# A change to a kernel

A Trainium2 kernel in raw Bass. Each change is traced through the code before it is run; then its result is given, and at the end why.

## The inputs

The reference program's inputs, by name, type and shape:

~~~text
x: float32 [3125, 256]
src: int32 [50000]
dst: int32 [50000]
edge_weight: float32 [50000]
L0_gnn_weight: float32 [256, 256]
L0_ffn_gate_w: float32 [256, 16]
L0_ffn_gate_b: float32 [16]
L0_ffn_w1: float32 [16, 256, 512]
L0_ffn_b1: float32 [16, 512]
L0_ffn_w2: float32 [16, 512, 256]
L0_ffn_b2: float32 [16, 256]
L0_ffn_gamma: float32 [256]
L0_ffn_beta: float32 [256]
L1_gnn_weight: float32 [512, 256]
L1_gnn_bias: float32 [256]
L1_ffn_Wg: float32 [256, 8]
L1_ffn_bg: float32 [8]
L1_ffn_W1: float32 [8, 256, 512]
L1_ffn_b1: float32 [8, 512]
L1_ffn_W2: float32 [8, 512, 256]
L1_ffn_b2: float32 [8, 256]
L2_gnn_Wq: float32 [2, 256, 256]
L2_gnn_Wk: float32 [2, 256, 256]
L2_gnn_Wv: float32 [2, 256, 256]
L2_gnn_Wo: float32 [2, 256, 256]
L2_gnn_ln_g: float32 [2, 256]
L2_gnn_ln_b: float32 [2, 256]
L2_gnn_w1: float32 [256, 1024]
L2_gnn_b1: float32 [1024]
L2_gnn_w2: float32 [1024, 256]
L2_gnn_b2: float32 [256]
L2_ffn_gate_w: float32 [256, 8]
L2_ffn_gate_b: float32 [8]
L2_ffn_W1: float32 [8, 256, 512]
L2_ffn_b1: float32 [8, 512]
L2_ffn_W2: float32 [8, 512, 256]
L2_ffn_b2: float32 [8, 256]
L3_gnn_W_in: float32 [256, 256]
L3_gnn_b_in: float32 [256]
L3_gnn_W1: float32 [3, 256, 256]
L3_gnn_b1: float32 [3, 256]
L3_gnn_g1: float32 [3, 256]
L3_gnn_be1: float32 [3, 256]
L3_gnn_W2: float32 [3, 256, 256]
L3_gnn_b2: float32 [3, 256]
L3_gnn_g_out: float32 [3, 256]
L3_gnn_b_out: float32 [3, 256]
L3_ffn_router_w: float32 [32, 256]
L3_ffn_router_b: float32 [32]
L3_ffn_W1: float32 [32, 256, 64]
L3_ffn_b1: float32 [32, 64]
L3_ffn_W2: float32 [32, 64, 256]
L3_ffn_b2: float32 [32, 256]
~~~

## The kernel

This version passes the check below. Parts that the changes do not touch are left out, as marked.

~~~python
import concourse.bass as bass
from concourse import mybir
from contextlib import ExitStack, contextmanager
FP = mybir.dt.float32
BF = mybir.dt.bfloat16
I32 = mybir.dt.int32
U32 = mybir.dt.uint32
ALU = mybir.AluOpType
ACT = mybir.ActivationFunctionType
AX = mybir.AxisListType
P = 128
D = 256
KD = D // P
NODES = 3125
NT = (NODES + P - 1) // P
NPAD = NT * P
LAST = NODES - (NT - 1) * P
EDGES = 50000
COLS = -(-EDGES // (P * 8)) * 8
# ... lines 20 to 22 left out
EU = 16
# ... lines 24 to 26 left out
CHUNKS = -(-((P * COLS + NT * (P - 1)) // P) // EU) * EU
SPAN_S = 2 * P
NS = -(-NPAD // SPAN_S)
BINS = NS * NT
STRIP = NT * SPAN_S
PAIR = 2 * NT
PAIRS = -(-NS // 2)
PIECES = -(-((P * COLS + BINS * (P - 1)) // P) // 8) * 8
HEADS = 8
DH = D // HEADS
EPS = 1e-5
BIG = float(2.0 ** 99)
SPARE = 1 + 2 * NPAD
BLOCKS = P // HEADS
WAVES = CHUNKS // BLOCKS
SPAN = WAVES * P
# ... lines 43 to 48 stand in the diff
    for i in range(unroll):
        step(i, i, 0)
    if n // unroll > 1:
        with eng.Fori(1, n // unroll) as k:
# ... lines 53 to 61 left out
def wait_staged(pool, sem, count, passed):
# ... lines 63 to 66 left out
    def link(ins):
        n[0] += 1
        ins.then_inc(sem, 1)
        eng.wait_ge(sem, n[0])
    return link
class Stage:
    def __init__(self, nc, stack):
        self.nc, self.stack, self.sems = nc, stack, []
    def sem(self, name):
        self.sems.append(self.nc.alloc_semaphore(f"{name}_{self.nc.next_id()}"))
        return self.sems[-1]
    def sb(self, name, shape, dt=FP):
        return self.stack.enter_context(self.nc.sbuf_tensor(f"{name}_{self.nc.next_id()}", shape, dt))
# ... lines 80 to 82 left out
        st = Stage(nc, stack)
# ... lines 84 to 89 left out
        self.chunks = Chunks(st)
        self.idx = st.sb(name + "_idx", [P, CHUNKS], I32)
        self.pay = st.sb(name + "_pay", [P, CHUNKS * 3])
class Routing:
    def __init__(self, st, picks, experts, weighted):
        self.chunks = token_chunks(picks, experts)
        self.bin = st.sb("bin", [1, self.chunks], I32)
        self.idx = st.sb("idx", [P, self.chunks], I32)
        self.home = st.sb("home", [P, self.chunks], I32)
# ... lines 99 to 106 stand in the diff
        self.ident = st.sb("ident", [P, P])
        self.ident_bf = st.sb("ident_bf", [P, P], BF)
        self.ones = st.sb("ones", [P, P])
        self.before = st.sb("before", [P, P])
        self.banks = st.stack.enter_context(nc.psum_tensor("banks", [P, 8 * 512], FP))
        self.ps = [self.banks[:, i * 512:(i + 1) * 512] for i in range(8)]
        self.table = nc.dram_tensor("table", (NPAD, D), FP, kind="Internal").ap()
        self.pairs = nc.dram_tensor("pairs", (NPAD, 2 * D), FP, kind="Internal").ap()
        self.spill = nc.dram_tensor("spill", (CHUNKS // GS, P, GS * D), FP, kind="Internal").ap()
# ... lines 116 to 122 stand in the diff
        self.piece_end = st.sb("piece_end", [1, PAIR * PAIRS], I32)
def tile_of(buf, t, width=D):
    return buf[:, bass.ds(t * width, width)]
def tile_rows(table, t):
    return table[bass.ds(t * P, P), :]
def make_constants(nc, K):
    with stage(nc) as st:
        ii = st.sb("ii", [P, PIECES], I32)
        made, ready, chain = st.sem("made"), st.sem("ready"), st.sem("chain")
        with nc.Block() as block:
            @block.gpsimd
            def _(pool):
                nc.gpsimd.iota(ii[:, :], pattern=[[1, PIECES]], base=0, channel_multiplier=0).then_inc(made, 1)
                nc.gpsimd.memset(K.ident[:, :], 0.0).then_inc(chain, 1)
# ... lines 137 to 147 left out
def load_nodes(nc, K, x, beside):
    with stage(nc) as st:
        zeroed, loaded = st.sem("zeroed"), st.sem("loaded")
# ... lines 151 to 175 left out
    G, rc, base = (st.sb(x, [parts, bins]) for x in ("G", "rc", "base"))
# ... lines 177 to 179 left out
            st.sb("past", [bins, slots]))
# ... lines 181 to 184 left out
def bin_starts(nc, K, dve, link, total, cols, bufs, rows, counted):
    S, G, rc, ci, ni, nf, ce, start, base = bufs
    V = nc.vector
# ... lines 188 to 201 left out
def chunk_bins(nc, K, dve, link, ce, ends, past, compared, chunk_bin):
# ... lines 203 to 214 left out
def place(nc, K, total, picks, parts, bins, cols, slots, chunk_bin):
    with stage(nc) as st:
        S = st.sb("S", [parts, bins * cols])
        T = st.sb("T", [parts, bins * cols]) if len(picks) > 1 else S
        st_bufs, base, ce, ends, past = start_buffers(st, S, parts, bins, slots)
        pos = st.sb("pos", [parts, cols])
        posi = st.sb("posi", [parts, cols], I32)
        lane = st.sb("lane", [parts, cols], I32)
        chunk = st.sb("chunk", [parts, cols], I32)
        S3 = S[:, :].rearrange("p (b c) -> p b c", c=cols)
        T3 = T[:, :].rearrange("p (b c) -> p b c", c=cols)
        chain, rows, counted = st.sem("chain"), st.sem("rows_counted"), st.sem("all_counted")
        compared = [st.sem("compared"), st.sem("binned")]
        with nc.Block() as block:
            @block.tensor
            def _(pe):
                pe.wait_ge(rows, 1)
                count_products(nc, K, st_bufs, parts, bins).then_inc(counted, 1)
                count_bins(nc, K, pe, past, compared)
            @block.vector
            def _(dve):
                link = linker(dve, chain)
                V = nc.vector
                bin_starts(nc, K, dve, link, total, cols, st_bufs, rows, counted)
                link(V.tensor_scalar(base[:, :], base[:, :], -1.0, None, ALU.add))
                for mask, lanes, chunks in picks:
                    m3 = mask.rearrange("p (b c) -> p b c", c=cols)
                    for b in range(bins):
                        last = V.scalar_tensor_tensor(T3[:, b, :], S3[:, b, :], base[:, b:b + 1], m3[:, b, :],
                                                      ALU.add, ALU.mult)
                    link(last)
                    link(V.tensor_reduce(pos[:, :], T3.rearrange("p b c -> p c b"), AX.X, ALU.add))
                    link(V.tensor_copy(posi[:, :], pos[:, :]))
                    V.tensor_scalar(lane[:, :], posi[:, :], P - 1, None, ALU.bitwise_and)
                    link(V.tensor_scalar(chunk[:, :], posi[:, :], 7, None, ALU.logical_shift_right))
                    V.tensor_copy(lanes, lane[:, :])
                    link(V.tensor_copy(chunks, chunk[:, :]))
                chunk_bins(nc, K, dve, link, ce, ends, past, compared, chunk_bin)
class Scatter:
    def __init__(self, nc, st, table, row, pay):
        self.nc, self.table, self.row, self.pay, self.words = nc, table, row, pay, table.shape[1]
        self.landed = [st.sem(f"landed{h}") for h in range(4)]
        self.next, self.sent = 0, [0] * 4
    def columns(self, pool, count, ready=None):
        W = self.words
# ... lines 260 to 275 left out
    n, chunks = lane.shape[1], home.shape[1]
# ... lines 277 to 280 left out
        at = st.sb("at", [P, n, chunks])
        row, second, own, spare = (st.sb(x, [P, chunks]) for x in ("row", "second", "own", "spare"))
        own_i = st.sb("own_i", [P, chunks], I32)
        chain, numbered = st.sem("chain"), st.sem("numbered")
        made, placed, done = (st.sem(x) for x in ("made", "placed", "done"))
# ... lines 286 to 320 left out
class Digits:
    def __init__(self, nc, K, st, L):
        self.L, self.J = L, P // L
        self.same, self.prior, self.less = (st.sb(x, [P, P]) for x in ("same", "prior", "less"))
        self.late = st.sb("late", [P, 4, P], BF)
        self.one = st.sb("one", [P, L])
    def fill(self, nc, K, link):
        V, L, J = nc.vector, self.L, self.J
        three = lambda x: x[:, :].rearrange("p (j l) -> p j l", l=L)
# ... lines 330 to 335 left out
class PieceStarts:
    def __init__(self, st, N):
        self.ci, self.ni = (st.sb(x, [P, N], I32) for x in ("ci", "ni"))
        self.nf, self.upto, self.sums, self.ends = (st.sb(x, [P, N]) for x in ("nf", "upto", "sums", "ends"))
        self.summed, self.lowered = st.sem("summed"), st.sem("lowered")
    def tensor(self, nc, K, pe, digits):
        L, N = digits.L, self.nf.shape[1]
# ... lines 343 to 347 left out
        V = nc.vector
# ... lines 349 to 361 left out
        self.all, self.pair = st.sb("all", [P, N]), st.sb("pair", [P, NT])
        self.sums = st.sb("sums", [P, N])
# ... lines 364 to 373 left out
        V = nc.vector
# ... lines 375 to 390 left out
def rank(nc, K, digits, low, high, N, starts, row, slots, beside):
# ... lines 392 to 398 left out
    digit_iota, nought = K.ps[7][:, 0:WIDEST], K.ps[7][:, WIDEST:WIDEST + 1]
    fills = -(-NB // BF5)
    with stage(nc) as st:
# ... lines 402 to 404 left out
        counts = places[:, :, :, :].rearrange("p b d n -> p (b d n)")[:, 0:N * NB]
# ... lines 406 to 448 left out
            S = st2.sb("S", [P, N * NB])
# ... lines 450 to 503 left out
        with stage(nc) as st3:
# ... lines 505 to 510 left out
                st3.sem(x) for x in ("turned", "copied", "paired", "masked", "muted", "looked", "picked", "reduced", "chain",
                                     "ready"))
# ... lines 513 to 515 left out
            with nc.Block() as block:
# ... lines 517 to 520 left out
                def _(pe):
                    for i in range(UNITS + 2):
# ... lines 523 to 543 left out
                        if 0 <= i - 2 < UNITS:
# ... lines 545 to 548 left out
                            for u in range(UNIT):
                                b, h = divmod(u, J)
                                bank = K.ps[6 + h][:, b * 2 * N:(b + 1) * 2 * N]
# ... lines 552 to 607 left out
def number_pieces(nc, K, ends, beside):
    half = PIECES // 2
    with stage(nc) as st:
        past = st.sb("past", [PAIR, PAIRS, PIECES], BF)
# ... lines 612 to 614 left out
        compared, summed, chain, ended, moved = (st.sem(x) for x in ("compared", "summed", "chain", "ended", "moved"))
        with nc.Block() as block:
# ... lines 617 to 635 left out
            def _(dve):
                link = linker(dve, chain)
                V = nc.vector
                V.tensor_scalar(end_i[:, :], ends[0:PAIR, :], 1.0, None, ALU.add).then_inc(ended, 1)
# ... lines 640 to 647 left out
                link(last)
                link(V.tensor_copy(K.piece_bin[:, :], bins[:, :]))
def number_chunks(nc, K, ends, beside):
# ... lines 651 to 657 stand in the diff
        with nc.Block() as block:
            @block.gpsimd
            def _(pool):
                beside(pool)
            @block.sync
            def _(sp):
                sp.wait_ge(numbered, 1)
                sp.dma_start(K.chunk_table, to.all[:, :]).then_inc(kept, 16)
                sp.wait_ge(kept, 16)
# ... lines 667 to 670 left out
            def _(dve):
                link = linker(dve, chain)
                link(nc.vector.memset(fresh[:, :], 1.0))
                chunk_bins(nc, K, dve, link, ends, flat, past, compared, to.bin)
# ... lines 675 to 682 stand in the diff
class Rows:
    def __init__(self, st, name):
        self.pay = st.sb(name + "_pay", [P, COLS * 3])
        self.row = st.sb(name + "_row", [P, COLS], I32)
LOW = 64
HIGH = NPAD // LOW
def load_keys(nc, K, src, dst, weight, of_bin, of_node, bins, nodes, digits):
    with stage(nc) as st:
# ... lines 691 to 695 left out
        tables = ((K.bin_table, (-1.0, -1.0, 0.0)), (K.dst_table, (0.0, -1.0, -1.0)))
# ... lines 697 to 746 left out
def read_table(nc, table, out, chunk_table=None, chunks=None):
# ... lines 748 to 756 left out
def place_edges(nc, K, src, dst, weight, bins, nodes, scatter):
# ... lines 758 to 762 left out
    with stage(nc) as st:
# ... lines 764 to 766 left out
        pieces, chunks = PieceStarts(st, PAIRS), NodeStarts(st, HIGH)
# ... lines 768 to 791 left out
def build_adjacency(nc, K):
    QUADS = PIECES // 4
    RQ = 3
# ... lines 795 to 798 left out
        zeros = st.sb("zeros", [P, 512])
        lanes = st.sb("lanes", [P, RQ, 4, P])
        spans = st.sb("spans", [P, RQ, 4, SPAN_S])
        strips = st.sb("strips", [P, HELD * SPAN_S])
        cleared, placed, summed, evacuated, copied = (
            st.sem(x) for x in ("cleared", "placed", "summed", "evacuated", "copied"))
        stored = [st.sem(f"stored{h}") for h in range(2)]
        banks = -(-(BINS + 1) // 2)
# ... lines 807 to 875 left out
class Ring:
    R, SLICE = 5, 5
    def __init__(self, nc, K, st):
        self.K, self.slices, self.groups = K, NT // self.SLICE, -(-NS // 2)
# ... lines 880 to 894 left out
def spmm(nc, K, x, out, ring, beside=None):
    R, SLICE, GROUPS, slices = ring.R, ring.SLICE, ring.groups, ring.slices
    with stage(nc) as st:
        used, kept = st.sem("used"), st.sem("kept")
# ... lines 899 to 945 left out
def layer_norm(nc, K, src, dst, affine=None, residual=False, beside=None, ahead=None, landed=None):
# ... lines 947 to 954 left out
        passed = [st.sem(f"passed{m}") for m in range(2)]
# ... lines 956 to 1008 left out
def dense(nc, K, sources, weights, bias, outs, norm=None, ahead=None):
    width = sum(o[0] for o in outs)
    nsrc = len(sources)
    tables = [o for o in outs if o[1] in ("table", "both")]
# ... lines 1013 to 1021 left out
        staged, turned, copied, summed, written = (st.sem(n) for n in ("staged", "turned", "copied", "summed", "written"))
# ... lines 1023 to 1030 left out
        stat, chain, var_ok, root, scaled, normed, kept = (
            st.sem(x) for x in ("stat", "chain", "var_ok", "root", "scaled", "normed", "kept"))
# ... lines 1033 to 1052 left out
                        tab, src = (target, ring[:, j, n, 0:wd]) if kind == "table" else (target[1], tile_of(target[0], t, wd))
# ... lines 1054 to 1154 left out
                            to = ring[:, j, n, 0:wd] if kind == "table" else tile_of(target if kind == "sb" else target[0], t, wd)
# ... lines 1156 to 1171 left out
        loaded, tilted, copied, summed, written = (st.sem(x) for x in ("loaded", "tilted", "copied", "summed", "written"))
# ... lines 1173 to 1234 left out
        self.experts, self.hid, _ = w2.shape
# ... lines 1236 to 1246 left out
    experts, _, hid = w1.shape
# ... lines 1248 to 1251 left out
    R = 4
    LAG = 5
# ... lines 1254 to 1257 left out
        rows = st.sb("rows", [P, R, D])
# ... lines 1259 to 1262 left out
        gathered = [st.sem(f"gathered{j}") for j in range(R)]
        stored = [st.sem(f"stored{j}") for j in range(R)]
        spread, cleared = st.sem("spread"), st.sem("cleared")
        biased, turned, copied, hidden, acted, summed, written = (
            st.sem(x) for x in ("biased", "turned", "copied", "hidden", "acted", "summed", "written"))
# ... lines 1268 to 1370 left out
def combine(nc, K, picks, weights, first, dst, relu=False):
    G = 5
    with stage(nc) as st:
        rows = st.sb("rows", [P, 2 * picks, G, D])
# ... lines 1375 to 1406 left out
def route(nc, K, r, gate, experts, picks, mode, ahead):
    gate_w, gate_b = gate
    with stage(nc) as big:
# ... lines 1410 to 1412 left out
        lane, chunk = big.sb("lane", [P, picks * NT]), big.sb("chunk", [P, picks * NT])
# ... lines 1414 to 1417 left out
        with stage(nc) as st:
            top = st.sb("top", [P, NT * 8])
            at = st.sb("at", [P, NT * 8], U32)
# ... lines 1421 to 1423 left out
            chain, asked, answered, numbered = (st.sem(x) for x in ("chain", "asked", "answered", "numbered"))
# ... lines 1425 to 1477 left out
        part = [slice(p * NT, (p + 1) * NT) for p in range(picks)]
# ... lines 1479 to 1481 left out
def moe(nc, K, gate, w1, b1, w2, b2, picks, mode, func, relu_out=False, after=None):
    experts = w1.shape[0]
    with stage(nc) as st:
# ... lines 1485 to 1490 left out
        else:
            combine(nc, K, picks, r.weights, K.xn, K.agg)
            layer_norm(nc, K, K.agg, K.agg, affine=after, residual=True)
def one_hot(nc, edges, K, hot, i):
# ... lines 1495 to 1512 stand in the diff
        vals = st.sb("vals", [P, VALS, GS * D])
        hot = st.sb("hot", [P, HOTS, GS, P])
        hotT = st.sb("hotT", [P, 2, GS * P])
        prod = st.sb("prod", [P, 2, GS * D])
        msg = [buf[:, 0:GS * W].rearrange("p (q d) -> p q d", d=DH + 1) for buf in K.spare]
        scores = st.sb("scores", [P, 2, P])
# ... lines 1519 to 1525 stand in the diff
        after = st.sb("after", [HEADS, B + 1])
        past = st.sb("past", [HEADS, 2, B])
# ... lines 1528 to 1550 stand in the diff
                gather_rows(nc, pool, edges, K.pairs, rows, idxr, gathered, staged, passed, product, spilled, GS)
            @block.sync
            def _(sp):
                n = RING // GS
                for i in range(S + BEHIND):
                    if i < S:
                        j = i % n
                        sp.wait_ge(gathered[j], 16 * GS * (i // n + 1))
                        sp.dma_start(K.spill[i, :, :].rearrange("p (c d) -> p c d", d=D),
                                     rows[:, GS * j:GS * (j + 1), D:2 * D]).then_inc(spilled[j], 16)
                    g = i - BEHIND
                    if g >= 0:
                        sp.wait_ge(spilled[g % n], 16 * (g // n + 1))
                        if g >= VALS:
                            sp.wait_ge(weighed, g - VALS + 1)
                        sp.dma_start(vals[:, g % VALS, :], K.spill[g, :, :]).then_inc(loaded[g % VALS], 16)
            @block.vector
# ... lines 1568 to 1580 stand in the diff
                                    ALU.mult).then_inc(weighed, 1)
                def peaks_of_rows(v):
                    dve.wait_ge(flipped, v + 1)
                    V.tensor_tensor_scan(peak[:, 0:P], G.reset[:, v, 0:P], flat, -BIG, ALU.add, ALU.max)
                    link(V.tensor_tensor_scan(peak[:, P:2 * P][:, ::-1], G.reset[:, v, 1:P + 1][:, ::-1], flat[:, ::-1],
                                              -BIG, ALU.add, ALU.max))
                    V.tensor_tensor(ends[:, :, :], G.of_block[:, :].unsqueeze(1).broadcast_to([P, 2, B]),
                                    peak[:, P - 1:P + 1].unsqueeze(2).broadcast_to([P, 2, B]), ALU.mult).then_inc(ended, 1)
                def carry(v):
                    a = v * B
                    dve.wait_ge(moved, v + 1)
                    V.tensor_tensor_scan(before[:, a + 1:a + B + 1], G.through_f[:, a:a + B], small[:, 0:B],
                                         before[:, a:a + 1], ALU.add, ALU.max)
                    link(V.tensor_tensor_scan(after[:, 0:B][:, ::-1], G.through_r[:, a:a + B][:, ::-1],
                                              small[:, B:2 * B][:, ::-1], -BIG, ALU.add, ALU.max))
                    V.tensor_tensor(past[:, 0, :], before[:, a:a + B], G.joint[:, a:a + B], ALU.add)
                    if v:
                        V.tensor_scalar(risen[:, :], after[:, 0:1], before[:, a:a + 1], before[:, a:a + 1], ALU.max,
                                        ALU.subtract)
                    V.tensor_tensor(past[:, 1, :], after[:, 1:B + 1], G.joint[:, a + 1:a + B + 1], ALU.add).then_inc(carried, 1)
                def shift(v):
                    dve.wait_ge(spread, v + 1)
                    link(V.tensor_tensor(ends[:, :, :], spans.rearrange("p (w b) -> p w b", b=B),
                                         G.of_block[:, :].unsqueeze(1).broadcast_to([P, 2, B]), ALU.mult))
                    if v:
                        V.tensor_scalar(head_hot[:, :], K.iota[0:HEADS, 0:P], G.lane[:, v:v + 1], None, ALU.is_equal)
                    link(V.tensor_reduce(into[:, :], ends[:, :, :], AX.X, ALU.add))
                    link(V.tensor_tensor_scan(peak[:, 0:P], G.reset[:, v, 0:P], flat, into[:, 0:1], ALU.add, ALU.max))
                    if v:
                        dve.wait_ge(faded, v)
                        V.scalar_tensor_tensor(head_fade[:, :], K.ident[0:HEADS, 0:HEADS], fade[:, 0:1],
                                               K.ident[0:HEADS, 0:HEADS], ALU.mult, ALU.subtract).then_inc(framed, 1)
                    link(V.tensor_tensor_scan(peak[:, P:2 * P][:, ::-1], G.reset[:, v, 1:P + 1][:, ::-1],
                                              peak[:, 0:P][:, ::-1], into[:, 1:2], ALU.add, ALU.max))
                    V.tensor_tensor(over[:, :], flat, peak[:, P:2 * P], ALU.subtract).then_inc(shifted, 1)
# ... lines 1616 to 1796 stand in the diff
        turned = st.sem("turned")
        with nc.Block() as block:
            @block.tensor
            def _(pe):
                for g, group in enumerate(groups):
# ... lines 1802 to 1804 left out
                    last.then_inc(turned, 1)
            def copies(parity, wait, copy):
                for g, group in enumerate(groups):
                    if g % 2 == parity:
                        wait(turned, g + 1)
# ... lines 1810 to 1824 left out
        self.of_headT = st.sb("of_headT", [HEADS, P])
# ... lines 1826 to 1829 left out
def find_segments(nc, K, edges, G):
    B = BLOCKS
    C = CHUNKS
    with stage(nc) as st:
# ... lines 1834 to 1843 left out
        with nc.Block() as block:
# ... lines 1845 to 1859 left out
            def _(dve):
                link = linker(dve, chain)
                V = nc.vector
                ident = K.ident[:, :]
# ... lines 1864 to 1888 left out
        at = t * SPAN_S + t % 2 * P
# ... lines 1890 to 1899 left out
        fetched, raised, kept = st.sem("fetched"), st.sem("raised"), st.sem("kept")
        loaded, staged, biased, turned, copied, hidden, acted, summed, added = (
            st.sem(x) for x in ("loaded", "staged", "biased", "turned", "copied", "hidden", "acted", "summed", "added"))
# ... lines 1903 to 1990 left out
        self.weights = st.sb("weights", [P, 2, layers, KD, D])
        self.columns = st.sb("columns", [P, 2, 3, layers, KD])
        self.stats = st.sb("stats", [P, KD, FEATURE_GROUPS * 6])
        self.scale, self.shift = st.sb("scale", [P, KD]), st.sb("shift", [P, KD])
# ... lines 1995 to 2008 left out
        mv, rstd, tmp, scale = (st.sb(x, shape) for x, shape in (("mv", [P, KD, 2]), ("rstd", [P, KD]), ("tmp", [P, KD]),
                                                                 ("scale", [P, KD])))
        ready, summed, written, measured, chain, asked, root = (
            st.sem(x) for x in ("ready", "summed", "written", "measured", "chain", "asked", "root"))
# ... lines 2013 to 2078 left out
        normed, turned, written = (st.sem(x) for x in ("normed", "turned", "written"))
# ... lines 2080 to 2123 left out
        spmm(nc, K, K.xn, K.agg, ring, beside=beside[0])
# ... lines 2125 to 2128 left out
        layer_norm(nc, K, K.x, K.xn, ahead=ring.ahead)
        spmm(nc, K, K.xn, K.agg, ring, beside=beside[1])
# ... lines 2131 to 2133 left out
    acc = K.room
# ... lines 2135 to 2138 left out
        G = Segments(st)
# ... lines 2140 to 2180 left out
        st.stack.enter_context(nc.allow_non_contiguous_dma(reason="short rows of biases and of the L3 router"))
        K = Core(nc, st)
# ... lines 2183 to 2226 left out
~~~

## The check

Each version is built for the chip and then run in the instruction-level simulator with its race detector on. The run must end, and the outputs must be finite and agree with the reference within bounds. A version can fail by a data race, a semaphore race, a deadlock, NaN or inf, wrong values, a read of memory that it has not written, or a refusal by the build. The simulator fills memory that was never written with NaN and refuses most reads of bytes that still belong to an earlier tile. The race detector takes semaphore waits and drains, with what follows from them, as order. Queue order serves between TensorE's matmuls and transposes, except in the row-tile case below; on another engine it does not order a compute instruction's write after an earlier compute instruction's read, whatever the distance. It also counts as data races, when nothing orders them, two engines on one PSUM bank and 32-partition quadrant, reads included; two matmuls from different row tiles of one tiling mode into one bank and quadrant; and two Pool instructions in which different Q7 cores both read or both write the same 16 partitions, the cores being counted from each operand's start partition. A wait on an engine's compute instruction covers its earlier compute instructions. Most reads of SBUF or PSUM bytes last written under another tensor's name are refused, padding included.

## Change 1, to the kernel above

~~~diff
--- before.py
+++ after.py
@@ -43,6 +43,7 @@
 RUNS = 4
 GS = 4
 WIDE = HEADS * (DH + 1)
+SUMS = 3
 def token_chunks(picks, experts):
     return (picks * NPAD + experts * (P - 1)) // P
 def steps(eng, n, unroll, lag, step):
@@ -99,8 +100,8 @@
         self.weights = [st.sb(f"weight{p}", [P, NT]) for p in range(picks)] if weighted else None
 class Chunks:
     def __init__(self, st):
-        self.all = st.sb("chunks", [1, 2 * CHUNKS + 1], I32)
-        self.bin, self.bank = self.all[:, 0:CHUNKS], self.all[:, CHUNKS:2 * CHUNKS + 1]
+        self.all = st.sb("chunks", [1, 4 * CHUNKS], I32)
+        self.bin, self.bank, self.next, self.ended = (self.all[:, n * CHUNKS:(n + 1) * CHUNKS] for n in range(4))
 class Core:
     def __init__(self, nc, st):
         self.iota = st.sb("iota", [P, PIECES])
@@ -116,7 +117,7 @@
         self.home_rows = nc.dram_tensor("home_rows", (SPARE + token_chunks(2, 16) * P, D), FP, kind="Internal").ap()
         self.bin_table = nc.dram_tensor("bin_table", (PIECES * P, 3), FP, kind="Internal").ap()
         self.adjacency = nc.dram_tensor("adjacency", (NS, P, STRIP), FP, kind="Internal").ap()
-        self.chunk_table = nc.dram_tensor("chunk_table", (1, 2 * CHUNKS + 1), I32, kind="Internal").ap()
+        self.chunk_table = nc.dram_tensor("chunk_table", (1, 4 * CHUNKS), I32, kind="Internal").ap()
         self.parked = nc.dram_tensor("parked", (P, NT * D), FP, kind="Internal").ap()
         self.dst_table = nc.dram_tensor("dst_table", (CHUNKS * P, 3), FP, kind="Internal").ap()
         self.piece_bin = st.sb("piece_bin", [1, PIECES], I32)
@@ -651,7 +652,8 @@
     with stage(nc) as st:
         flat, past = st.sb("flat", [NT, NT + 1]), st.sb("past", [NT, CHUNKS])
         fresh, nth = st.sb("fresh", [1, CHUNKS + 1]), st.sb("nth", [1, CHUNKS + 1])
-        nth_i = st.sb("nth_i", [1, CHUNKS + 1], I32)
+        third_i = st.sb("third_i", [1, CHUNKS + 1], I32)
+        third, turn_of, other = (st.sb(x, [1, CHUNKS + 1]) for x in ("third", "turn_of", "other"))
         to = Chunks(st)
         chain, numbered, kept = st.sem("chain"), st.sem("numbered"), st.sem("kept")
         compared = [st.sem("compared"), st.sem("binned")]
@@ -675,8 +677,18 @@
                 link(nc.vector.tensor_copy(nth[:, 0:CHUNKS], K.ps[2][0:1, 0:CHUNKS]))
                 link(nc.vector.tensor_tensor(fresh[:, 1:CHUNKS], nth[:, 1:CHUNKS], nth[:, 0:CHUNKS - 1], ALU.not_equal))
                 link(nc.vector.tensor_tensor_scan(nth[:, :], fresh[:, :], fresh[:, :], 0.0, ALU.add, ALU.max))
-                link(nc.vector.tensor_copy(nth_i[:, :], nth[:, :]))
-                nc.vector.tensor_scalar(to.bank, nth_i[:, :], 1, None, ALU.bitwise_and).then_inc(numbered, 1)
+                link(nc.vector.tensor_scalar(third_i[:, :], nth[:, :], 171.0, None, ALU.mult))
+                link(nc.vector.tensor_scalar(third_i[:, :], third_i[:, :], 9, None, ALU.logical_shift_right))
+                link(nc.vector.tensor_copy(third[:, :], third_i[:, :]))
+                link(nc.vector.scalar_tensor_tensor(turn_of[:, :], third[:, :], -float(SUMS), nth[:, :], ALU.mult, ALU.add))
+                nc.vector.tensor_scalar(to.bank, turn_of[:, 0:CHUNKS], float(8 - SUMS), 512.0, ALU.add, ALU.mult)
+                link(nc.vector.tensor_scalar(third[:, :], turn_of[:, :], float(SUMS - 1), -float(SUMS), ALU.is_ge, ALU.mult))
+                link(nc.vector.tensor_tensor(other[:, :], turn_of[:, :], third[:, :], ALU.add))
+                nc.vector.tensor_scalar(to.next, other[:, 0:CHUNKS], float(9 - SUMS), 512.0, ALU.add, ALU.mult)
+                link(nc.vector.tensor_scalar(third[:, :], turn_of[:, :], 0.0, float(SUMS), ALU.is_equal, ALU.mult))
+                link(nc.vector.tensor_tensor(other[:, :], turn_of[:, :], third[:, :], ALU.add))
+                last = nc.vector.tensor_scalar(to.ended, other[:, 1:CHUNKS + 1], float(7 - SUMS), 512.0, ALU.add, ALU.mult)
+                last.then_inc(numbered, 1)
 class Keys:
     def __init__(self, st, name):
         self.low, self.high = st.sb(name + "_low", [P, COLS]), st.sb(name + "_high", [P, COLS])
@@ -1495,18 +1507,18 @@
     at = edges.pay[:, bass.ds(i * (3 * GS), 3 * GS)].rearrange("p (c w) -> p c w", w=3)[:, :, 1]
     return nc.vector.tensor_tensor(hot, K.iota[:, 0:P].unsqueeze(1).broadcast_to([P, GS, P]),
                                    at.unsqueeze(2).broadcast_to([P, GS, P]), ALU.is_equal)
-LAG = 8
+LAG = 9
 RING = 16
-HOTS = 10
+HOTS = 11
 MSGS = 2
 VALS = 3
-BEHIND = 5
+BEHIND = 6
 def attention(nc, K, edges, G, q, acc):
     S = CHUNKS // GS
     GW = BLOCKS // GS
     B = BLOCKS
     W = WIDE
-    BIN, BANK = edges.chunks.bin, edges.chunks.bank
+    BIN, BANK, NEXT, ENDED = edges.chunks.bin, edges.chunks.bank, edges.chunks.next, edges.chunks.ended
     with stage(nc) as st:
         idxr = st.sb("idxr", [P, 2 * RING], I32)
         rows = st.sb("rows", [P, RING, 2 * D])
@@ -1519,7 +1531,7 @@
         weights = st.sb("weights", [P, 2, P])
         peak = st.sb("peak", [P, 2 * P])
         over = st.sb("over", [P, P])
-        zeros = st.sb("zeros", [P, W])
+        nought = st.sb("nought", [1, P + W], BF)
         ends = st.sb("ends", [P, 2, B])
         into = st.sb("into", [P, 2])
         before = st.sb("before", [HEADS, CHUNKS + 1])
@@ -1528,23 +1540,33 @@
         risen, fade = st.sb("risen", [HEADS, 1]), st.sb("fade", [HEADS, 1])
         head_hot, head_fade = st.sb("head_hot", [HEADS, P]), st.sb("head_fade", [HEADS, HEADS])
         lowered = st.sb("lowered", [P, HEADS])
-        turns = K.ps[0]
-        misc = K.ps[5]
+        turns, misc = K.ps[0], K.ps[4]
         flat, spans, scale = misc[:, 0:P], misc[:, P:P + 2 * B], misc[:, P + 2 * B:P + 2 * B + HEADS]
         small = misc[0:HEADS, P + 2 * B + HEADS:P + 4 * B + HEADS]
         gathered = [st.sem(f"gathered{j}") for j in range(RING // GS)]
         spilled = [st.sem(f"spilled{j}") for j in range(RING // GS)]
         loaded = [st.sem(f"loaded{j}") for j in range(VALS)]
-        staged, passed, onehot, turned, copied, queried, product, scored = (
-            st.sem(x) for x in ("staged", "passed", "onehot", "turned", "copied", "queried", "product", "scored"))
+        staged, passed, onehot, turned, copied, queried, halved, product, scored = (
+            st.sem(x) for x in ("staged", "passed", "onehot", "turned", "copied", "queried", "halved", "product", "scored"))
         flipped, chain, ended, moved, carried, spread, faded, framed, shifted, raised, returned, weighted = (
             st.sem(x) for x in ("flipped", "chain", "ended", "moved", "carried", "spread", "faded", "framed", "shifted",
                                 "raised", "returned", "weighted"))
-        scaled, read, rescaled, weighed, slotted, cleared, summed, kept, zeroed = (
-            st.sem(x) for x in ("scaled", "read", "rescaled", "weighed", "slotted", "cleared", "summed", "kept", "zeroed"))
+        scaled, read, rescaled, weighed, slotted, cleared, summed, kept = (
+            st.sem(x) for x in ("scaled", "read", "rescaled", "weighed", "slotted", "cleared", "summed", "kept"))
+        def queries(c, hh):
+            return K.ps[1 + (2 * c + hh) % 3]
         def full(i):
             v = (i - 1) // GW - 1
             return v if (i - 1) % GW == 0 and 0 <= v < WAVES else None
+        def tables(engine, what, g):
+            least, most, why = what
+            _, values = nc.values_load_multi_w_load_instructions(
+                least[0:1, GS * g:GS * (g + 1)], [engine], min_val=most[0], max_val=most[1],
+                skip_runtime_bounds_check_because=why)
+            return values
+        tiles = (BIN, (0, NT - 1), "chunk_bins counts the tiles that end before a chunk, of all but the last")
+        sums, clears, full_sums = ((table, ((8 - SUMS) * 512, 7 * 512), "number_chunks writes the start of one of the banks of sums")
+                                   for table in (BANK, NEXT, ENDED))
         with nc.Block() as block:
             @block.gpsimd
             def _(pool):
@@ -1568,13 +1590,34 @@
             def _(dve):
                 V = nc.vector
                 link = linker(dve, chain)
+                def place(i):
+                    if i >= HOTS:
+                        dve.wait_ge(summed, GS * (i - HOTS + 1))
+                    one_hot(nc, edges, K, hot[:, i % HOTS, :, :], i).then_inc(onehot, 1)
+                def multiply(c):
+                    j = c % (RING // GS)
+                    dve.wait_ge(queried, c + 1)
+                    dve.wait_ge(gathered[j], 16 * GS * (c // (RING // GS) + 1))
+                    if c >= 2:
+                        dve.wait_ge(scored, c - 1)
+                    for hh in range(2):
+                        V.tensor_tensor(
+                            prod[:, c % 2, hh * 2 * D:(hh + 1) * 2 * D].rearrange("p (c d) -> p c d", d=D),
+                            queries(c, hh)[:, 0:2 * D].rearrange("p (c d) -> p c d", d=D),
+                            rows[:, GS * j + 2 * hh:GS * j + 2 * hh + 2, 0:D], ALU.mult).then_inc(product if hh else halved, 1)
+                def score(c):
+                    v, at = c // GW, c % GW * GS * HEADS
+                    dve.wait_ge(product, c + 1)
+                    if v >= 2 and at == 0:
+                        dve.wait_ge(flipped, v - 1)
+                    V.tensor_reduce(scores[:, v % 2, at:at + GS * HEADS],
+                                    prod[:, c % 2, :].rearrange("p (h d) -> p h d", d=DH), AX.X, ALU.add).then_inc(scored, 1)
                 def weigh(g):
-                    v = g // GW
+                    v, at = g // GW, g % GW * GS * HEADS
                     if g >= MSGS:
                         dve.wait_ge(summed, GS * (g - MSGS + 1))
                     dve.wait_ge(loaded[g % VALS], 16 * (g // VALS + 1))
                     dve.wait_ge(weighted, v + 1)
-                    at = g % GW * GS * HEADS
                     V.tensor_tensor(msg[g % MSGS][:, :, 0:DH],
                                     vals[:, g % VALS, :].rearrange("p (q d) -> p q d", d=DH),
                                     weights[:, v % 2, at:at + GS * HEADS].unsqueeze(2).broadcast_to([P, GS * HEADS, DH]),
@@ -1616,181 +1659,161 @@
                 def lower(v):
                     dve.wait_ge(scaled, v)
                     V.tensor_scalar(lowered[:, :], scale, 1.0, None, ALU.add).then_inc(read, 1)
-                def rescale(v):
-                    k = v * B
-                    b = dve.value_load(BANK[0:1, k:k + 1], min_val=0, max_val=1)
+                def rescale(v, start):
                     dve.wait_ge(read, v)
-                    dve.wait_ge(summed, k)
-                    dve.wait_ge(zeroed, k - 1)
-                    bank = K.banks[:, bass.ds(b * 512 + 6 * 512, W)].rearrange("p (h d) -> p h d", d=DH + 1)
+                    dve.wait_ge(summed, v * B)
+                    bank = K.banks[:, bass.ds(start, W)].rearrange("p (h d) -> p h d", d=DH + 1)
                     V.tensor_tensor(bank, bank, lowered[:, :].unsqueeze(2).broadcast_to([P, HEADS, DH + 1]),
                                     ALU.mult).then_inc(rescaled, 1)
-                V.memset(zeros[:, :], 0.0)
+                V.memset(nought[:, :], 0.0)
                 V.memset(before[:, 0:1], -BIG)
                 V.memset(after[:, B:B + 1], -BIG)
-                V.memset(K.banks[:, 6 * 512:8 * 512], 0.0)
+                V.memset(K.banks[:, (8 - SUMS) * 512:8 * 512], 0.0).then_inc(cleared, 1)
+                place(0)
                 V.memset(acc[:, :], 0.0).then_inc(cleared, 1)
-                dve.wait_ge(cleared, 1)
                 for i in range(S + LAG):
-                    last, done = full(i - 1), full(i - 2)
-                    if i < S:
-                        if i >= 2:
-                            dve.wait_ge(turned, i - 1)
-                        if i >= HOTS:
-                            dve.wait_ge(summed, GS * (i - HOTS + 1))
-                        one_hot(nc, edges, K, hot[:, i % HOTS, :, :], i).then_inc(onehot, 1)
-                    if i >= LAG:
-                        weigh(i - LAG)
-                    if done:
-                        lower(done)
-                    if last is not None:
-                        peaks_of_rows(last)
-                    c = i - 2
-                    if 0 <= c < S:
-                        j = c % (RING // GS)
-                        dve.wait_ge(queried, c + 1)
-                        dve.wait_ge(gathered[j], 16 * GS * (c // (RING // GS) + 1))
-                        if c >= 2:
-                            dve.wait_ge(scored, c - 1)
-                        for hh in range(2):
-                            mul = V.tensor_tensor(
-                                prod[:, c % 2, hh * 2 * D:(hh + 1) * 2 * D].rearrange("p (c d) -> p c d", d=D),
-                                K.ps[1 + 2 * (c % 2) + hh][:, 0:2 * D].rearrange("p (c d) -> p c d", d=D),
-                                rows[:, GS * j + 2 * hh:GS * j + 2 * hh + 2, 0:D], ALU.mult)
-                        mul.then_inc(product, 1)
-                    if last is not None:
-                        carry(last)
-                    if 0 <= c < S:
-                        dve.wait_ge(product, c + 1)
-                        v, at = c // GW, c % GW * GS * HEADS
-                        if v >= 2 and at == 0:
-                            dve.wait_ge(flipped, v - 1)
-                        V.tensor_reduce(scores[:, v % 2, at:at + GS * HEADS],
-                                        prod[:, c % 2, :].rearrange("p (h d) -> p h d", d=DH),
-                                        AX.X, ALU.add).then_inc(scored, 1)
-                    if last is not None:
-                        shift(last)
-                    if done:
-                        rescale(done)
+                    one, two, three, four = (full(i - n) for n in range(1, 5))
+                    if four:
+                        starts = tables(mybir.EngineType.DVE, sums, GW * four)
+                    if 0 <= i - 2 < S:
+                        multiply(i - 2)
+                    if two is not None:
+                        shift(two)
+                    if four:
+                        rescale(four, starts[0])
+                    if i + 1 < S:
+                        if i >= 1:
+                            dve.wait_ge(turned, i)
+                        place(i + 1)
+                    if one is not None:
+                        peaks_of_rows(one)
+                    if three:
+                        lower(three)
+                    if 0 <= i - 2 < S:
+                        score(i - 2)
+                    if 0 <= i + 1 - LAG < S:
+                        weigh(i + 1 - LAG)
+                    if one is not None:
+                        carry(one)
             @block.tensor
             def _(pe):
-                def values(g, banks, part):
+                def query(c, part, at):
+                    if part == 0:
+                        pe.wait_ge(copied, c + 1)
+                        if c >= 2:
+                            pe.wait_ge(product, c - 1)
+                    elif c >= 1:
+                        pe.wait_ge(halved, c)
+                    for n in (2 * part, 2 * part + 1):
+                        last = nc.tensor.matmul(queries(c, part)[:, n % 2 * D:(n % 2 + 1) * D],
+                                                hotT[:, c % 2, n * P:(n + 1) * P], tile_of(q, at[n]), start=True, stop=True)
+                    if part:
+                        last.then_inc(queried, 1)
+                def values(g, starts, others):
                     pe.wait_ge(weighed, g + 1)
                     pe.wait_ge(slotted, g + 1)
-                    for n in part:
+                    for n in range(GS):
                         k = GS * g + n
                         if k >= 2:
-                            pe.wait_ge(zeroed, k - 1)
+                            pe.wait_ge(kept, k - 1)
+                        nc.tensor.matmul(K.banks[:, bass.ds(others[n], W)], nought[0:1, 0:P], nought[0:1, P:P + W],
+                                         start=True, stop=True)
                         if k and k % B == 0:
                             pe.wait_ge(rescaled, k // B)
-                        nc.tensor.matmul(K.banks[:, bass.ds(banks[n] * 512 + 6 * 512, W)], hot[:, g % HOTS, n, :],
+                        nc.tensor.matmul(K.banks[:, bass.ds(starts[n], W)], hot[:, g % HOTS, n, :],
                                          K.spare[g % MSGS][:, n * W:(n + 1) * W],
                                          start=False, stop=True, skip_group_check=True).then_inc(summed, 1)
                 pe.wait_ge(cleared, 1)
                 for i in range(S + LAG):
-                    last, done = full(i - 1), full(i - 2)
+                    one, two, three = (full(i - n) for n in range(1, 4))
                     g = i - LAG
                     if 0 <= i - 1 < S:
-                        _, tiles = nc.values_load_multi_w_load_instructions(
-                            BIN[0:1, GS * (i - 1):GS * i], [mybir.EngineType.PE], min_val=0, max_val=NT - 1,
-                            skip_runtime_bounds_check_because="chunk_bins counts the tiles that end before a chunk, of all but the last")
+                        at = tables(mybir.EngineType.PE, tiles, i - 1)
                     if g >= 0:
-                        _, banks = nc.values_load_multi_w_load_instructions(
-                            BANK[0:1, GS * g:GS * (g + 1)], [mybir.EngineType.PE], min_val=0, max_val=1,
-                            skip_runtime_bounds_check_because="number_chunks writes one bit")
-                    if last is not None:
-                        pe.wait_ge(scored, GW * (last + 1))
-                        if last:
-                            pe.wait_ge(weighted, last)
-                        nc.tensor.transpose(flat, scores[:, last % 2, :], K.ident[:, :]).then_inc(flipped, 1)
+                        starts = tables(mybir.EngineType.PE, sums, g)
+                        others = tables(mybir.EngineType.PE, clears, g)
+                    if 0 <= i - 1 < S:
+                        query(i - 1, 0, at)
+                    if two is not None:
+                        pe.wait_ge(carried, two + 1)
+                        nc.tensor.matmul(spans, G.of_headT[:, :], past[:, :, :].rearrange("p w b -> p (w b)"), start=True,
+                                         stop=True).then_inc(spread, 1)
+                    if one is not None:
+                        pe.wait_ge(scored, GW * (one + 1))
+                        if one:
+                            pe.wait_ge(weighted, one)
+                        nc.tensor.transpose(flat, scores[:, one % 2, :], K.ident[:, :]).then_inc(flipped, 1)
+                    if 0 <= i - 1 < S:
+                        query(i - 1, 1, at)
                     if i < S:
                         pe.wait_ge(onehot, i + 1)
                         if i:
                             pe.wait_ge(copied, i)
                         for n in range(GS):
-                            turn_ = nc.tensor.transpose(turns[:, n * P:(n + 1) * P], hot[:, i % HOTS, n, :], K.ident[:, :])
-                        turn_.then_inc(turned, 1)
-                    if 0 <= i - 1 < S:
-                        c = i - 1
-                        pe.wait_ge(copied, c + 1)
-                        if c >= 2:
-                            pe.wait_ge(product, c - 1)
-                        for n, t in enumerate(tiles):
-                            query = nc.tensor.matmul(K.ps[1 + 2 * (c % 2) + n // 2][:, n % 2 * D:(n % 2 + 1) * D],
-                                                     hotT[:, c % 2, n * P:(n + 1) * P], tile_of(q, t), start=True, stop=True)
-                        query.then_inc(queried, 1)
-                    if done:
-                        pe.wait_ge(framed, done)
-                        pe.wait_ge(shifted, done + 1)
-                        nc.tensor.matmul(scale, head_hot[:, :], head_fade[:, :], start=True, stop=True).then_inc(scaled, 1)
-                    if last is not None:
-                        pe.wait_ge(ended, last + 1)
+                            last = nc.tensor.transpose(turns[:, n * P:(n + 1) * P], hot[:, i % HOTS, n, :], K.ident[:, :])
+                        last.then_inc(turned, 1)
+                    if g >= 0:
+                        if g == 0:
+                            pe.wait_ge(cleared, 2)
+                        values(g, starts, others)
+                    if one is not None:
+                        pe.wait_ge(ended, one + 1)
                         nc.tensor.matmul(small, G.of_head[:, :], ends[:, :, :].rearrange("p w b -> p (w b)"), start=True,
                                          stop=True).then_inc(moved, 1)
-                    if g >= 0:
-                        values(g, banks, range(0, 2))
-                    if done is not None:
-                        pe.wait_ge(raised, done + 1)
-                        if done:
-                            pe.wait_ge(read, done)
+                    if two is not None:
+                        pe.wait_ge(shifted, two + 1)
+                        if two:
+                            pe.wait_ge(framed, two)
+                            nc.tensor.matmul(scale, head_hot[:, :], head_fade[:, :], start=True, stop=True).then_inc(scaled, 1)
+                    if three is not None:
+                        pe.wait_ge(raised, three + 1)
+                        if three:
+                            pe.wait_ge(read, three)
                         nc.tensor.transpose(flat, over[:, :], K.ident[:, :]).then_inc(returned, 1)
-                    if g >= 0:
-                        values(g, banks, range(2, GS))
-                    if last is not None:
-                        pe.wait_ge(carried, last + 1)
-                        nc.tensor.matmul(spans, G.of_headT[:, :], past[:, :, :].rearrange("p w b -> p (w b)"), start=True,
-                                         stop=True).then_inc(spread, 1)
             @block.scalar
             def _(act):
-                def keep(k, t, b):
-                    act.wait_ge(summed, k + 1)
-                    if k:
-                        act.wait_ge(zeroed, k)
-                    bank = K.banks[:, bass.ds((1 - b) * 512 + 6 * 512, W)]
-                    nc.scalar.activation(tile_of(acc, t, W), bank, ACT.Copy).then_inc(kept, 1)
-                    act.wait_ge(kept, k + 1)
-                    nc.scalar.activation(bank, zeros[:, :], ACT.Copy).then_inc(zeroed, 1)
-                act.wait_ge(cleared, 1)
+                def slot(g):
+                    v, at = g // GW, g % GW * GS * HEADS
+                    if g >= MSGS:
+                        act.wait_ge(summed, GS * (g - MSGS + 1))
+                    act.wait_ge(weighted, v + 1)
+                    nc.scalar.activation(msg[g % MSGS][:, :, DH], weights[:, v % 2, at:at + GS * HEADS],
+                                         ACT.Copy).then_inc(slotted, 1)
+                act.wait_ge(cleared, 2)
                 for i in range(S + LAG):
-                    last, done = full(i - 1), full(i - 2)
+                    two, three = full(i - 2), full(i - 3)
                     g = i - LAG
                     if g >= 0:
-                        _, tiles = nc.values_load_multi_w_load_instructions(
-                            BIN[0:1, GS * g:GS * (g + 1)], [mybir.EngineType.Activation], min_val=0, max_val=NT - 1,
-                            skip_runtime_bounds_check_because="chunk_bins counts the tiles that end before a chunk, of all but the last")
-                        _, nexts = nc.values_load_multi_w_load_instructions(
-                            BANK[0:1, GS * g + 1:GS * (g + 1) + 1], [mybir.EngineType.Activation], min_val=0, max_val=1,
-                            skip_runtime_bounds_check_because="number_chunks writes one bit")
-                        v, at = g // GW, g % GW * GS * HEADS
-                        if g >= MSGS:
-                            act.wait_ge(summed, GS * (g - MSGS + 1))
-                        act.wait_ge(weighted, v + 1)
-                        nc.scalar.activation(msg[g % MSGS][:, :, DH], weights[:, v % 2, at:at + GS * HEADS],
-                                             ACT.Copy).then_inc(slotted, 1)
+                        at = tables(mybir.EngineType.Activation, tiles, g)
+                        starts = tables(mybir.EngineType.Activation, full_sums, g)
+                    if two:
+                        act.wait_ge(carried, two + 1)
+                        nc.scalar.activation(fade[:, :], risen[:, :], ACT.Exp, scale=-1.0).then_inc(faded, 1)
                     if i < S:
                         act.wait_ge(turned, i + 1)
                         if i >= 2:
                             act.wait_ge(queried, i - 1)
                         nc.scalar.activation(hotT[:, i % 2, :], turns, ACT.Copy).then_inc(copied, 1)
-                    if done is not None:
-                        act.wait_ge(shifted, done + 1)
+                    if two is not None:
+                        act.wait_ge(shifted, two + 1)
                         nc.scalar.activation(over[:, :], over[:, :], ACT.Exp).then_inc(raised, 1)
                     if g >= 0:
-                        for n in range(0, 2):
-                            keep(GS * g + n, tiles[n], nexts[n])
-                    if done is not None:
-                        act.wait_ge(returned, done + 1)
-                        if done >= 2:
-                            act.wait_ge(weighed, GW * (done - 1))
-                            act.wait_ge(slotted, GW * (done - 1))
-                        nc.scalar.activation(weights[:, done % 2, :], flat, ACT.Copy).then_inc(weighted, 1)
-                    if g >= 0:
-                        for n in range(2, GS):
-                            keep(GS * g + n, tiles[n], nexts[n])
-                    if last:
-                        act.wait_ge(carried, last + 1)
-                        nc.scalar.activation(fade[:, :], risen[:, :], ACT.Exp, scale=-1.0).then_inc(faded, 1)
-                act.wait_ge(zeroed, CHUNKS)
+                        for n in range(GS):
+                            k = GS * g + n
+                            act.wait_ge(summed, k + 1)
+                            if k:
+                                act.wait_ge(kept, k)
+                            nc.scalar.activation(tile_of(acc, at[n], W), K.banks[:, bass.ds(starts[n], W)],
+                                                 ACT.Copy).then_inc(kept, 1)
+                    if three is not None:
+                        act.wait_ge(returned, three + 1)
+                        if three >= 2:
+                            act.wait_ge(weighed, GW * (three - 1))
+                            act.wait_ge(slotted, GW * (three - 1))
+                        nc.scalar.activation(weights[:, three % 2, :], flat, ACT.Copy).then_inc(weighted, 1)
+                    if 0 <= g + 1 < S:
+                        slot(g + 1)
+                act.wait_ge(kept, CHUNKS)
 def turn(nc, K, src, dst):
     groups = [range(g, min(g + 4, WAVES)) for g in range(0, WAVES, 4)]
     with stage(nc) as st:
~~~

### Trace

1. Hunks, in order.
 - `SUMS = 3` is new.
 - `Chunks.all` grows from `2 * CHUNKS + 1` to `4 * CHUNKS` words, with views bin, bank, next, ended; `chunk_table` grows alike.
 - `number_chunks` drops `nth_i`, adds `third_i`, `third`, `turn_of`, `other`, and writes bank starts.
 - LAG 9, HOTS 11, BEHIND 6.
 - `zeros` becomes `nought`, bf16 [1, P+W].
 - Misc moves to bank 4, queries rotate over banks 1 to 3, sums use banks 5 to 7.
 - `halved` is added and `zeroed` removed; `cleared` reaches 2.
 - The DVE, PE and ACT loops are reordered. PE now clears the next sum bank by a zero matmul; ACT only copies out.

2. Constants. COLS = 392, so CHUNKS = 416, S = 104, B = 16, WAVES = 26, GW = 4, W = 264. `full(i)` gives v at i = 4v+5. So `one`, `two`, `three`, `four` give v at i = 4v+6, +7, +8, +9. With v = 25 the last is i = 109, below S+LAG = 113. Weigh is guarded to g < 104, values ends at i = 112 with g = 103, and slot is guarded.

3. Table arithmetic. `nth` runs from 1 to at most 26, as `fresh[416]` stays 1. Does 171n >> 9 equal n // 3? n=2: 342 gives 0; 3: 513 gives 1; 23: 3933 gives 7; 24: 4104 gives 8; 26: 4446 gives 8. Yes. `turn_of` is n mod 3. Bank is (t+5)*512. Next: t=0,1,2 gives banks 6, 7, 5. Ended, from chunk k+1's turn: t=1 gives 5, 2 gives 6, 0 gives 7, which is that turn's predecessor. All starts lie in 2560..3584, and 3584+264 < 4096.

4. Ordering in `number_chunks`. `to.next` reads `other` without a link, and `other` is rewritten later. The intervening `link(...third...)` waits on a later DVE instruction, which covers the read. `third` is likewise linked at each reuse. `last.then_inc(numbered, 1)` covers all four views before the DMA of `to.all`; every column is written, given that `chunk_bins` fills `to.bin`. The body of `read_table` is left out, so it is not judged.

5. Sum banks, PE against ACT. Keep k reads turn(k+1)-1. While it runs, PE can be at chunk k+1 only, because chunk k+2 waits `kept` ≥ k+1. Chunk k+1 touches turn(k+1) and turn(k+1)+1. Three banks, all different. Can the clear at k destroy an uncopied tile? Bank turn(k)+1 belongs to the tile two back, whose last chunk is at most k-2; `pe.wait_ge(kept, k - 1)` covers keep k-2.

6. Rescale against ACT and PE. It writes turn(vB) after `dve.wait_ge(summed, v * B)`. Keep vB-1 reads turn(vB)-1. Keep vB-2 reads turn(vB-1)-1, which also differs whether or not chunk vB is fresh. Keep vB-3 might share the bank, but chunk vB-1 waited `kept` ≥ vB-2 before its sum. PE's concurrent clear is on the next bank, and the accumulation waits `rescaled`. The dropped `zeroed` waits are thus replaced.

7. Written bits. The first tile uses turn 1, bank 6, memset to zero and never cleared by matmul. The Trainium skill's PSUM page says a matmul without the start flag adds where the bit is set and overwrites where it is clear; a zero seed is right either way. Later banks get a `start=True` zero matmul over exactly the 264 columns, leaving zeros with bits set. DVE's rescale leaves the bits alone, and the next matmul adds. A junk keep at k=0 reads bank 5, memset.

8. The zero matmul's operands: `nought[0:1, 0:P]` and `nought[0:1, P:P + W]`, both bf16 in SBUF, K=1, M=128, N=264. The memset precedes the first `cleared` increment, and `pe.wait_ge(cleared, 1)` covers it. Is the later K=128 matmul on that bank ordered? Both start at row 0 and are not different row tiles of one mode; TensorE queue order serves. `cleared` is incremented by two DVE instructions in order, and no clear intervenes.

9. Query banks. Index 2c+hh mod 3: c=0 uses 1,2; c=1 uses 3,1; c=2 uses 2,3. Part 0 of c reuses index 2c-3, second half of c-2: `product` ≥ c-1. Part 1 reuses 2c-2, first half of c-1: `halved` ≥ c. Both exact.

10. Misc bank 4, all in one bank. Flat → DVE scans → `ended` → small → carry → `carried` → spans → shift → `shifted` → scale → lower → `read` → flat back → ACT copy → `weighted` → next flat. For v=0 scale is absent, and `raised`, following `shifted`, covers the DVE reads. No pair stays open.

11. Deadlock, trip i, all earlier trips done.
 - PE `query(i-1, 1)` needs `halved` ≥ i-1, from `multiply(i-2)`, first on DVE's trip i; that needs `queried` from PE trip i-1.
 - Turn i needs `place(i)`, placed in DVE trip i-1.
 - `values(i-9)` needs weigh and slot of i-9, both in trip i-1.
 - At `two`, shift needs spans, early on PE, and `faded`, first on ACT.
 - At `one`, small follows values; peaks sits before DVE's weigh, and carry comes last.
 - At `three`, the return transpose needs `lower`, ahead of weigh on DVE. Weigh then needs `weighted`; ACT reaches that after keep, and slot follows it.
 - At `four`, rescale needs only finished sums and `read`; PE waits for it inside values.
 No cycle appears.

12. Slot reuse. Place(i+1) waits `summed` ≥ 4(i-9), releasing chunk-group i-10, with 11 slots. Weigh(g) waits sums of g-2. `lowered` is rewritten at 4v+8 after rescale(v-1) at 4v+5; the weigh at 4v+6 waits a sum following `rescaled`. `risen` is rewritten after shift waited `faded`. `over` and `peak` are reused after `weighted`.

13. Spill and reload. Load g follows spill g+6. Gathering g+6 into four slots needs product(g+2), DVE trip g+4, while weigh(g) is trip g+8. Load g waits weigh(g-3), trip g+5, needing rows only to g+3, already spilled. No stall. Spill g+4 shares `spilled[g % 4]`; its reuse ordering lies in `gather_rows`, left out and unchanged.

14. Space. The persistent tables add 3324 bytes; attention adds 2048 for hot and saves 272. The total cannot be formed from the printed lines. PE now holds twelve loaded values at a time; the builder's register budget is not shown.

15. Weighing: no fault follows from the printed lines. The riskiest access is the PE clear of a sum bank while ACT evacuates and DVE rescales others; `pe.wait_ge(kept, k - 1)` with three distinct banks closes it. A pass is forecast, with residual doubt on space and registers.

Verdict before the run: it passes the check (chance of passing: 79 in 100).

### Result

The version passed the check.

## Why change 1 passed

A near version failed with a data race:

~~~text
RaceCondition: Single-core race (core 0)
WRITE(x_7572) without proper synchronization with prior op WRITE(x_7572) which is Activation instruction #1423, but this WRITE is only synchronized with Activation instructions through #1421.
Prior Instruction I-37281 : ACT Activation out=[dt.float32@x_7572_set:R[Activation_tmp_37279][[6600, 128], [1, 264]]] in=[dt.float32@banks_set:R[Activation_tmp_37273][[4096, 128], [1, 264]], 0, 1, 0] func=ActivationFunctionType.Copy  update:S[kept_21984]++1
[cut]
~~~

From that version to this one:

~~~diff
--- before.py
+++ after.py
@@ -1802,4 +1802,6 @@
                             k = GS * g + n
                             act.wait_ge(summed, k + 1)
+                            if k:
+                                act.wait_ge(kept, k)
                             nc.scalar.activation(tile_of(acc, at[n], W), K.banks[:, bass.ds(starts[n], W)],
                                                  ACT.Copy).then_inc(kept, 1)
~~~

Several chunks can belong to one tile, and every chunk's copy writes that tile's slice, `tile_of(acc, at[n], W)`. `to.ended` comes from `other[:, 1:CHUNKS + 1]`, the next chunk's turn minus one. An inner chunk therefore copies the preceding bank, not its own tile's; the tile's last chunk copies its own sums. That last write must land last.

The line that orders it is `act.wait_ge(kept, k)`: each copy adds 1 to `kept`, so copy k starts after copies 0 to k-1 have finished.

The near version lacked only that line and its `if k:`. Copy k then had `act.wait_ge(summed, k + 1)`. Past the first chunk of a group, PE's chunk k had waited on `kept` at most to k - 1, which covers copies up to k-2, so copy k-1 stayed unordered.

The message agrees. Two writes to `x_7572` clash, and the prior one is an ACT Copy from `banks` that updates `kept`. Its row of 6600 is 25 tiles of 264, so `x_7572` is `acc`. The new write was ordered only through #1421, not #1423. The second instruction is cut; likely it is the next copy.

The check takes semaphore waits and drains as order and says that queue order serves between TensorE's matmuls and transposes, except in the row-tile case; for another engine it names only a write after an earlier read. The message shows that ACT's issue order did not serve between these two writes either. The kernel before the change had `act.wait_ge(kept, k + 1)` and `act.wait_ge(zeroed, k)`.

On a chip. No chip run of this version is shown, and a pass in the simulator leaves that open.

The trace in hindsight. The forecast was right. Steps 5 and 6 carried it, closing the sum banks by `pe.wait_ge(kept, k - 1)` and three distinct turns, and their counts hold. The trace left out the write side: it traced what each copy reads, but not that successive copies write one slice of `acc`. It never quoted `act.wait_ge(kept, k)`, and step 15 named the PE clear as riskiest, while the near version broke at the copies. The pass settles step 14's doubts about space and about twelve loaded values on PE for this build. Step 13 rests partly on `gather_rows`, and step 4 on `chunk_bins` and `read_table`, all left out.

To carry over. To carry over, when a wait is removed or moved around repeated ACT copies, check the destination as well as the source: if two copies may write one slice, find the semaphore wait or explicit drain that covers the immediately preceding copy, since a wait routed through another engine may reach only the one before it.
